# A change to a kernel

A Trainium2 kernel in raw Bass. Each change is traced through the code before it is run; then its result is given, and at the end why.

## The inputs

From the reference program:

~~~python
kernel_name = 'mk_gnn_resnorm_d2_gnn_r8_a1c2d4'
~~~

The reference program's inputs, by name, type and shape:

~~~text
x: float32 [6250, 128]
src: int32 [106250]
dst: int32 [106250]
edge_attr_128: float32 [106250, 128]
L0_gnn_W: float32 [256, 384]
L0_gnn_b: float32 [256]
L0_gnn_gamma: float32 [256]
L0_gnn_beta: float32 [256]
L1_gnn_W1: float32 [128, 64]
L1_gnn_b1: float32 [64]
L1_gnn_W2: float32 [64, 128]
L1_gnn_b2: float32 [128]
L1_gnn_gamma: float32 [128]
L1_gnn_beta: float32 [128]
~~~

## The kernel

This version passes the check below. Parts that the changes do not touch are left out, as marked.

~~~python
from contextlib import ExitStack
import concourse.bass as bass
from concourse import mybir
ALU = mybir.AluOpType
ACT = mybir.ActivationFunctionType
AX_X = mybir.AxisListType.X
F32 = mybir.dt.float32
BF16 = mybir.dt.bfloat16
I32 = mybir.dt.int32
I16 = mybir.dt.int16
F16 = mybir.dt.float16
PE_ENGINE = mybir.EngineType.PE
DVE_ENGINE = mybir.EngineType.DVE
SP_ENGINE = mybir.EngineType.SP
P = 128
N_NODES, N_EDGES, H = 6250, 106250, 128
# ... lines 17 to 25 left out
G = 8
SLOTS = -(-((N_EDGES + 2 * -(-BLOCKS // 2) * P) // P) // (2 * G)) * (2 * G)
N_GROUPS = SLOTS // G
# ... lines 29 to 35 left out
EARLY, EARLY_BLOCKS, EARLY_TILES = 34, 16, 300
PAIRS = -(-BLOCKS // 2)
KEYS = 2 * PAIRS
def wait(eng, semaphore, value):
    if not isinstance(value, int) or value > 0:
        eng.wait_ge(semaphore, value)
def settle(eng, turns):
    eng.sem_inc(turns, 1)
def groups(eng, front, back, n, slots, lag=1, head=None):
    def turn(g, s, use):
        if not isinstance(g, int) or g < n:
            front(g, s, use)
        if back is not None and not (isinstance(g, int) and g < lag):
            back(g - lag, (s - lag) % slots, use if s >= lag else use - 1)
    head = head or 2 * slots
    for g in range(head):
        turn(g, g % slots, g // slots + 1)
    with eng.Fori(head // slots, n // slots) as it:
        for s in range(slots):
            turn(slots * it + s, s, it + 1)
    if back is not None:
        for g in range(n, n + lag):
            turn(g, g % slots, g // slots + 1)
def build(nc, x, src, dst, edge, W, bias, gamma0, beta0, W1, b1, W2, b2, gamma1, beta1, out):
    ctx = ExitStack()
    with ctx:
        def sb(name, shape, dt):
            return ctx.enter_context(nc.sbuf_tensor(name, shape, dt))
        def sem(name):
            return ctx.enter_context(nc.semaphore(name))
# ... lines 66 to 70 left out
        early_d = nc.dram_tensor("early_d", (P, EARLY, G * (H + 1)), F32).ap()
# ... lines 72 to 93 left out
        arena = sb("arena", [P, ARENA], F32)
# ... lines 95 to 97 left out
        def tmp(shape, dt):
            n = 1
            for s in shape:
                n *= s
            words = n if dt in (F32, I32) else -(-n // 2)
            v = arena[:, cursor[0]:cursor[0] + words]
            cursor[0] += words
            assert cursor[0] <= ARENA, cursor[0]
            if dt != F32:
                v = v.bitcast(dt)
                if dt in (BF16, I16, F16):
                    v = v[:, 0:n]
            if len(shape) == 2:
                v = v.rearrange("p (a b) -> p a b", a=shape[0])
            elif len(shape) == 3:
                v = v.rearrange("p (a b c) -> p a b c", a=shape[0], b=shape[1])
            return v
        psum = ctx.enter_context(nc.psum_tensor("psum", [P, 8, 512], F32))
        def bank(i):
            return psum[:, i, :]
# ... lines 118 to 121 left out
        IN_SLOTS = 3
# ... lines 123 to 184 left out
        s_wt, s_we, s_xt, s_xe = sem("w_transposed"), sem("w_copied"), sem("x_transposed"), sem("x_copied")
# ... lines 186 to 215 left out
        with nc.Block() as block:
            @block.sync
            def _(sp):
# ... lines 219 to 228 left out
                def load(g, s):
                    sp.dma_start(e_buf[:, s, :, 0:H], edge_in[:, bass.ds(g * G_IN, G_IN), :]).then_inc(s_el[s], 16)
# ... lines 231 to 235 left out
                for b0 in range(0, BLOCKS, 7):
# ... lines 237 to 239 left out
                    for k in range(7):
                        sp.dma_start(rec_d[:, bass.ds(last[k], 1), :], zeros.unsqueeze(1)).then_inc(s_lz, 16)
# ... lines 242 to 257 left out
            def _(pool):
# ... lines 259 to 278 left out
                for ramp, first in ((iota256[:], 1), (iota1b[:], 1), (iota1h[:], 1), (iota_t[:, :, 0:TILE_RUN], 0)):
                    nc.gpsimd.iota(ramp, [[1, ramp.shape[1]]] if len(ramp.shape) == 2 else [[ramp.shape[2], ramp.shape[1]], [1, ramp.shape[2]]],
                                   base=first, channel_multiplier=0, allow_small_or_imprecise_dtypes=True).then_inc(s_const, 1)
# ... lines 282 to 285 left out
                def scatter(it1, s):
# ... lines 287 to 289 left out
                    for k in range(G_IN):
                        nc.gpsimd.indirect_dma_start(rec_rows, bass.IndirectOffsetOnAxis(e_idx[:, s, k:k + 1], 0),
# ... lines 292 to 302 left out
                nc.gpsimd.indirect_dma_start(rec_rows, bass.IndirectOffsetOnAxis(row_i[0:TAIL, T_IN:T_ALL], 0),
# ... lines 304 to 308 left out
            def _(act):
                act.wait_ge(s_wt, 1)
                nc.scalar.activation(wabT, bank(4), ACT.Copy).then_inc(s_we, 1)
                nc.scalar.activation(weT[:], bank(5)[:, 0:Z], ACT.Copy).then_inc(s_we, 1)
                def xt(b):
# ... lines 314 to 316 left out
                    nc.scalar.activation(xT[:, b % 2, :], x_bank(b), ACT.Copy).then_inc(s_xe, 1)
                def tables(b):
# ... lines 319 to 321 left out
                    nc.scalar.activation(b_f[:, b % 2, :], bank(4 + b % 2)[:, Z:2 * Z], ACT.Copy).then_inc(s_bc, 1)
                    nc.scalar.activation(aparts[:, b, 0, :], bank(4 + b % 2)[:, 0:Z], ACT.Copy).then_inc(s_p[0], 1)
                    act.wait_ge(s_m[0], b + 1)
                    nc.scalar.activation(aparts[:, b, 1, :], bank(4 + b % 2)[:, 0:Z], ACT.Copy).then_inc(s_p[1], 1)
# ... lines 326 to 328 left out
                    nc.scalar.activation(aparts[:, b, 2, :], bank(4 + b % 2)[:, 0:Z], ACT.Copy).then_inc(s_p[2], 1)
                    act.wait_ge(s_bc, b + 1)
                    act.dma_start(b_tab[b * P:(b + 1) * P, :], b_f[:, b % 2, :]).then_inc(s_bst[b % 2], 16)
                def fill(g, s, used):
# ... lines 333 to 335 left out
                    cols = bass.ds(g * G_IN, G_IN)
                    nc.scalar.activation(e_buf[:, s, :, H:H + 1].bitcast(I32).rearrange("p g a -> p (g a)"), dst_i[:, cols], ACT.Copy).then_inc(s_er[s], 1)
                    nc.scalar.activation(e_buf[:, s, :, H + 1:H + 2].rearrange("p g a -> p (g a)"), loc1[:, cols], ACT.Copy).then_inc(s_er[s], 1)
                    nc.scalar.activation(e_idx[:, s, :], row_i[:, cols], ACT.Copy).then_inc(s_er[s], 1)
# ... lines 340 to 349 left out
                first = g // IN_SLOTS
                act.wait_ge(s_dl0, 32)
                nc.scalar.activation(t_buf[:, H:H + 1].bitcast(I32), dst_i[:, T_IN:T_ALL], ACT.Copy).then_inc(s_tr, 1)
                nc.scalar.activation(t_buf[:, H + 1:H + 2], loc1[:, T_IN:T_ALL], ACT.Copy).then_inc(s_tr, 1)
                def distance(t, k):
                    if not isinstance(t, int) or t >= HOTS:
                        act.wait_ge(s_lane, t + (1 - HOTS))
                    nc.scalar.activation(off_lane[:, k % HOTS, :], iota1h[:], ACT.Square, bias=lane_f[:, bass.ds(t, 1)]).then_inc(s_off, 1)
                def lanes(b):
                    act.wait_ge(s_card, 5 * b + 5)
                    distance(b * G_IN, 0)
                    for k in range(G_IN):
# ... lines 362 to 364 left out
                        if not isinstance(b, int) or t >= HOTS:
                            act.wait_ge(s_list, t + (1 - HOTS))
                        act.wait_ge(s_off, t + 1)
                        for i, v in enumerate((v_a, v_b)):
                            last = nc.scalar.activation(hot_lane[:, k % HOTS, i, :], off_lane[:, k % HOTS, :], ACT.Relu, bias=v[:, bass.ds(t, 1)], scale=-2048.0)
                        last.then_inc(s_lane, 1)
                with act.Fori(first, FILLED) as it:
# ... lines 372 to 393 left out
            def _(dve):
# ... lines 395 to 399 left out
                def hot(dest, hi, b):
                    n = dest.shape[1]
                    return nc.vector.tensor_tensor(by_col(dest), hi[:, bass.ds(b * G_IN, G_IN)].unsqueeze(1).broadcast_to([P, n // G_IN, G_IN]),
# ... lines 403 to 427 left out
                def early_enough():
                    after(nc.vector.tensor_scalar(early_key, tend[:, PAIRS - 1:PAIRS], float(G * EARLY), None, ALU.is_ge))
# ... lines 430 to 503 left out
                def hots(t, s, used):
                    if used is not None:
                        dve.wait_ge(s_list, used)
                    nc.vector.tensor_scalar(hot_tile[:, s, :].rearrange("p (a b) -> p a b", b=TILE_RUN), iota_t[:, :, 0:TILE_RUN],
                                            tile_f[:, bass.ds(t, 1)], None, ALU.is_equal).then_inc(s_hot, 1)
                def places(b):
                    cols = bass.ds(b * G_IN, G_IN)
# ... lines 511 to 550 left out
                after(nc.vector.tensor_scalar(l1_idx[:, 0:G * EARLY], l1_idx[:, 0:G * EARLY], early_key, None, ALU.add))
            @block.tensor
            def _(pe):
# ... lines 554 to 560 left out
                def transpose(b):
                    if b >= 2:
                        pe.wait_ge(s_xe, b - 1)
                    nc.tensor.transpose(x_bank(b), x_sb[:, b, :], ident[:]).then_inc(s_xt, 1)
                def product(b):
                    if b + 1 < BLOCKS:
                        transpose(b + 1)
                    pe.wait_ge(s_xe, b + 1)
# ... lines 569 to 603 left out
                def running(upto, first):
                    sums = RUNNING[:, 0:upto.shape[1] // G_IN]
                    return nc.tensor.matmul(sums, onesb, by_col(upto)[:, :, G_IN - 1], start=first, stop=True, skip_group_check=True)
# ... lines 607 to 624 left out
                def rank_dst(b, first):
# ... lines 626 to 630 left out
                    running(upto_d, first).then_inc(s_rnd, 1)
# ... lines 632 to 642 left out
                pe.wait_ge(s_xe, BLOCKS)
# ... lines 644 to 652 left out
        YG, YS = 4, 4
        Y_GROUPS = SLOTS // YG
        rec = tmp([YS, YG, REC], F32)
        bg = tmp([YS, YG, Z], F32)
        zb = tmp([YS, YG, Z], F32)
        hot = tmp([YS, YG, P], BF16)
        hotT = tmp([YS, YG, P], BF16)
        eT = tmp([2, YG, P], F32)
        zt = tmp([YS, 2, YG * P], F32)
        sq_junk = tmp([2, YG * P], F32)
        sums = tmp([4, Y_GROUPS], F32)
        totals = tmp([4], F32)
        assert cursor[0] <= APARTS_AT, (cursor[0], APARTS_AT)
        CG, CS = 5, 4
        CHUNKS = Y_GROUPS // CG
        assert Y_GROUPS % CG == 0 and CHUNKS % CS == 0
        ZL_AT = ARENA - CS * CG * Z * YG * P // P
        zl = arena[:, ZL_AT:ARENA].rearrange("p (g h n) -> p g h n", h=2, n=YG * P)
        AHEAD = 3
        s_zl = [sem(f"z_loaded{i}") for i in range(CS)]
        def piece(j):
            at = (j + 1) % CS * CG
            return slice(at, at + CG)
        assert ZL_AT + CG * Z * YG >= APARTS_AT
        s_rl = [sem(f"rec_loaded{i}") for i in range(YS)]
        s_bg = [sem(f"b_gathered{i}") for i in range(YS)]
        s_zs = [sem(f"z_stored{i}") for i in range(YS)]
# ... lines 680 to 684 left out
        with nc.Block() as block:
            @block.sync
            def _(sp):
# ... lines 688 to 690 left out
                def load(g, s, use):
                    wait(sp, s_bg[s], (use - 1) * (16 * YG))
# ... lines 693 to 696 left out
                    sp.dma_start(rec[:, s, :, :], rec_d[:, bass.ds(g * YG, YG), :]).then_inc(s_rl[s], 16)
                groups(sp, load, None, Y_GROUPS, YS)
                sp.wait_ge(s_zp, 2 * Y_GROUPS)
                for s in range(YS):
                    sp.wait_ge(s_zs[s], 16 * len(range(s, AHEAD * CG, YS)))
                for j in range(AHEAD):
                    sp.dma_start(zl[:, piece(j), :, :].rearrange("p g h n -> p g (h n)"), z_d[:, j * CG:(j + 1) * CG, :]).then_inc(s_zl[j], 16)
            @block.gpsimd
            def _(pool):
                def gather(g, s, use):
# ... lines 707 to 709 left out
                    for k in range(YG):
                        nc.gpsimd.indirect_dma_start(bg[:, s, k, :], None, b_tab,
                                                     bass.IndirectOffsetOnAxis(rec[:, s, k, H:H + 1].bitcast(I32), 0)).then_inc(s_bg[s], 16)
                groups(pool, gather, None, Y_GROUPS, YS)
                for s in range(YS):
                    pool.wait_ge(s_bg[s], (Y_GROUPS // YS) * 16 * YG)
            @block.vector
            def _(dve):
                def hots(g, s, use):
                    wait(dve, s_rl[s], use * 16)
                    wait(dve, s_oht, g - 3)
                    for k in range(YG):
                        last = nc.vector.tensor_scalar(hot[:, s, k, :], iota1b[:], rec[:, s, k, H + 1:H + 2], None, ALU.is_equal)
                    last.then_inc(s_oh, 1)
                def add(g, s, use):
                    wait(dve, s_bg[s], use * (16 * YG))
# ... lines 726 to 730 left out
                def behind(g, s, use):
                    wait(dve, s_et, g + 1)
                    wait(dve, s_zp, 2 * g - 2)
                    nc.vector.tensor_copy(eT[:, s % 2, :, :].rearrange("p g n -> p (g n)"), bank(1)).then_inc(s_ee, 1)
                    if not (isinstance(g, int) and g == 0):
                        add(g - 1, (s - 1) % YS, use if s >= 1 else use - 1)
                groups(dve, hots, behind, Y_GROUPS, YS)
                add(Y_GROUPS - 1, (Y_GROUPS - 1) % YS, (Y_GROUPS - 1) // YS + 1)
                n = [0]
                def after(ins):
                    n[0] += 1
                    ins.then_inc(s_fc, 1)
                    dve.wait_ge(s_fc, n[0])
                dve.wait_ge(s_gb, 32)
                dve.wait_ge(s_zc, 2 * Y_GROUPS)
                dve.wait_ge(s_sq, 2 * Y_GROUPS)
                mean, ex2, var = stat[:, 8:10], stat[:, 10:12], stat[:, 12:14]
                after(nc.vector.tensor_reduce(totals, sums, op=ALU.add, axis=AX_X))
                after(nc.vector.tensor_scalar(mean, totals[:, 0:2], 1.0 / N_EDGES, None, ALU.mult))
                after(nc.vector.tensor_scalar(ex2, totals[:, 2:4], 1.0 / N_EDGES, None, ALU.mult))
                after(nc.vector.tensor_tensor(var, mean, mean, ALU.mult))
                after(nc.vector.tensor_tensor(var, ex2, var, ALU.subtract))
                after(nc.vector.tensor_scalar(var, var, 0.0, BN_EPS, ALU.max, ALU.add))
                dve.wait_ge(s_fin, 1)
                after(nc.vector.reciprocal(ex2, var))
                after(nc.vector.tensor_tensor(bn_s, ex2, stat[:, 4:6], ALU.mult))
                after(nc.vector.tensor_tensor(mean, mean, bn_s, ALU.mult))
                after(nc.vector.tensor_tensor(bn_t, stat[:, 6:8], mean, ALU.subtract))
                after(nc.vector.tensor_scalar(stat[:, 4:5], bn_s[:, 1:2], -1.0, None, ALU.mult))
                after(nc.vector.tensor_scalar(stat[:, 5:6], bn_t[:, 1:2], -1.0, None, ALU.mult))
                after(nc.vector.memset(stat[:, 6:7], 2.0 ** -64))
            @block.scalar
            def _(act):
                def copies(g, s, use):
                    wait(act, s_rl[s], use * 16)
                    nc.scalar.activation(srcloc[:, bass.ds(g * YG, YG)], rec[:, s, :, H + 1:H + 2].rearrange("p g a -> p (g a)"), ACT.Copy).then_inc(s_sl, 1)
                    wait(act, s_oht, g + 1)
                    wait(act, s_zp, 2 * g - 6)
                    nc.scalar.activation(hotT[:, s, :, :].rearrange("p g n -> p (g n)"), bank(0).bitcast(BF16)[:, 0:YG * P], ACT.Copy).then_inc(s_ohe, 1)
                def keep(g, s, use):
                    wait(act, s_zs[s], (use - 1) * 16)
                    for h in range(2):
                        wait(act, s_zt, 2 * g + (h + 1))
                        nc.scalar.activation(zt[:, s, h, :], zt_bank(s, h), ACT.Copy, accum_out=sums[:, h, bass.ds(g, 1)]).then_inc(s_zc, 1)
                    for h in range(2):
                        wait(act, s_zc, 2 * g + (h + 1))
                        wait(act, s_sq, 2 * g + (h - 1))
# ... lines 778 to 785 stand in the diff
            def _(pe):
                def transposes(g, s, use):
                    wait(pe, s_oh, g + 1)
                    wait(pe, s_ohe, g)
                    for k in range(YG):
                        last = nc.tensor.transpose(bank(0).bitcast(BF16)[:, k * P:(k + 1) * P], hot[:, s, k, :], identb[:])
                    last.then_inc(s_oht, 1)
                    wait(pe, s_rl[s], use * 16)
                    wait(pe, s_ee, g)
                    for k in range(YG):
                        last = nc.tensor.transpose(bank(1)[:, k * P:(k + 1) * P], rec[:, s, k, 0:H], ident[:])
                    last.then_inc(s_et, 1)
                def product(g, s, use):
                    _, blocks = nc.values_load_multi_w_load_instructions(
                        blk_row[0:1, 0, bass.ds(g * YG, YG)], engines=[PE_ENGINE], min_val=0, max_val=BLOCKS - 1,
                        skip_runtime_bounds_check_because="the ids are clamped when made")
                    wait(pe, s_ohe, g + 1)
                    wait(pe, s_ee, g + 1)
                    for q in range(2):
                        wait(pe, s_za, 2 * g + (q - 1))
                        for a in range(2):
                            k = 2 * q + a
                            zp = bank(3 + q % 2)[:, a * Z:(a + 1) * Z]
                            nc.tensor.matmul(zp, eT[:, s % 2, k, :], weT[:], start=True, stop=False)
                            for part in range(3):
                                rhs = aparts[:, bass.ds(blocks[k], 1), part, :].rearrange("p a z -> p (a z)")
                                last = nc.tensor.matmul(zp, hotT[:, s, k, :], rhs, start=False, stop=(part == 2))
                        last.then_inc(s_zp, 1)
                def turn_over(g, s, use):
                    for h in range(2):
                        wait(pe, s_zc, 2 * g + (h - 3))
                        if h == 0:
                            wait(pe, s_za, 2 * g + 2)
                        for k in range(YG):
                            last = nc.tensor.transpose(zt_bank(s, h)[:, k * P:(k + 1) * P], zb[:, s, k, h * H:(h + 1) * H], ident[:])
                        last.then_inc(s_zt, 1)
                def behind(g, s, use):
                    product(g, s, use)
                    if not (isinstance(g, int) and g == 0):
                        turn_over(g - 1, (s - 1) % YS, use if s >= 1 else use - 1)
                groups(pe, transposes, behind, Y_GROUPS, YS)
                turn_over(Y_GROUPS - 1, (Y_GROUPS - 1) % YS, (Y_GROUPS - 1) // YS + 1)
        fresh()
        agg = tmp([BLOCKS + 3, H], F32)
        x_ring = tmp([2, G, H + 1], F32)
# ... lines 831 to 837 stand in the diff
            sem(n) for n in ("sigmoid", "one_less_sigmoid", "v_scaled", "logs", "softplus", "messageT", "hot32",
                             "message_transposed", "message_copied", "segment_product", "segment_added", "zero_weights"))
        PAUSE = EARLY_TILES // (CG * YG) // CS + 1
        assert EARLY_TILES == (PAUSE * CS - 1) * CG * YG
        def chunks(eng, step, pause=None, after_steps=0):
            for c in range(CS):
                step(c, c, 0)
            with eng.Fori(1, PAUSE) as it:
                for j in range(CS):
                    step(CS * it + j, j, it)
            if pause is not None:
                for j in range(after_steps):
                    step(CS * PAUSE + j, j, PAUSE)
                pause()
                for j in range(after_steps, CS if after_steps else 0):
                    step(CS * PAUSE + j, j, PAUSE)
            with eng.Fori(PAUSE + (1 if after_steps else 0), CHUNKS // CS) as it:
                for j in range(CS):
                    step(CS * it + j, j, it)
        def chunk_half(j, h):
            return zl[:, piece(j), h, :]
        def ring(j, g):
            return (CG * j + g) % 4
        fresh(after_ring)
        x1 = tmp([BLOCKS, H + 1], F32)
        norms = []
        def norm_arrays():
            norms.append([tmp([BLOCKS], F32) for _ in range(6)] + [tmp([BLOCKS, 6], F32), tmp([BLOCKS, 2], F32)])
        norm_arrays()
        xb = tmp([2, G, H + 1], F32)
        gi = tmp([4, G], I32)
        agg1 = tmp([2 * PAIRS, H + 1], F32)
        enh = tmp([BLOCKS, H], F32)
        scr0 = enh
        x1b = tmp([BLOCKS, H], F32)
        hT = tmp([2, 512], F32)
        w1s = tmp([64], F32)
        b1s = tmp([1], F32)
        fresh(BLOCKS * H)
        gb = tmp([2, H], F32)
        w2s = tmp([H], F32)
        assert cursor[0] <= (BLOCKS + 3) * H
        s_xs = sem("x1_stored")
        eps = stat[:, 14:15]
# ... lines 882 to 886 left out
        class Norm:
# ... lines 888 to 897 left out
                for b in BY_DVE[i]:
                    last = nc.vector.bn_aggr(self.two[:, b, :], self.six[:, b, :])
                last.then_inc(self.dve, 1)
            def dve_root(self, i):
                nc.vector.wait_ge(self.act, 5 * i + 5)
                nc.vector.reciprocal(self.root[:, PARTS[i]], self.deviation[:, PARTS[i]]).then_inc(self.inverted, 1)
                nc.vector.wait_ge(self.inverted, 2 * i + 1)
                a = span(BY_ACT[i])
                nc.vector.tensor_tensor(self.less_scaled[:, a], self.less_mean[:, a], self.root[:, a], ALU.mult).then_inc(self.inverted, 1)
            def act_stats(self, i, y, junk):
                a = span(BY_ACT[i])
                for b in BY_ACT[i]:
                    last = nc.scalar.activation(junk[:, b, :], y[:, b, 0:H], ACT.Copy, accum_out=self.total[:, b:b + 1])
                last.then_inc(self.act, 1)
                nc.scalar.wait_ge(self.act, 5 * i + 1)
                nc.scalar.activation(self.less_mean[:, a], self.total[:, a], ACT.Copy, scale=-1.0 / H).then_inc(self.act, 1)
                nc.scalar.wait_ge(self.act, 5 * i + 2)
                for b in BY_ACT[i]:
                    last = nc.scalar.activation(junk[:, b, :], y[:, b, 0:H], ACT.Square, bias=self.less_mean[:, b:b + 1],
                                                accum_out=self.squares[:, b:b + 1])
                last.then_inc(self.act, 1)
            def act_root(self, i):
                d, a = span(BY_DVE[i]), span(BY_ACT[i])
                nc.scalar.wait_ge(self.act, 5 * i + 3)
                nc.scalar.activation(self.deviation[:, a], self.squares[:, a], ACT.Sqrt, bias=eps, scale=1.0 / H).then_inc(self.act, 1)
                nc.scalar.wait_ge(self.dve, 2 * i + 2)
                nc.scalar.activation(self.deviation[:, d], self.two[:, d, 1:2].rearrange("p b a -> p (b a)"), ACT.Sqrt, bias=eps).then_inc(self.act, 1)
            def dve_scale(self, i, y, dest, written):
                for b in BY_DVE[i]:
                    last = nc.vector.tensor_scalar(dest[:, b, 0:H], y[:, b, 0:H], self.two[:, b, 0:1], self.root[:, b:b + 1], ALU.subtract, ALU.mult)
                last.then_inc(written, 1)
            def act_scale(self, i, y, dest, written):
                nc.scalar.wait_ge(self.inverted, 2 * i + 2)
                for b in BY_ACT[i]:
                    last = nc.scalar.activation(dest[:, b, 0:H], y[:, b, 0:H], ACT.Identity, bias=self.less_scaled[:, b:b + 1], scale=self.root[:, b:b + 1])
                last.then_inc(written, 1)
        norm0 = Norm("norm0", norms[0])
        s_x1w, s_x1a, s_t1, s_t1c = sem("x1_by_dve"), sem("x1_by_act"), sem("x1_transposed"), sem("x1T_copied")
        CH = [(b, min(4, BLOCKS - b)) for b in range(0, BLOCKS, 4)]
        x1T = agg
        s_eps = sem("eps_made")
        flat = x_sb[:].rearrange("p b f -> p (b f)")
        x1e = flat[:, 0:EARLY_BLOCKS * (H + 1)].rearrange("p (b f) -> p b f", f=H + 1)
        x_ring2 = flat[:, 0:2 * G * (H + 1)].rearrange("p (s k f) -> p s k f", s=2, k=G)
# ... lines 942 to 954 stand in the diff
        s_xb2 = [sem(f"early_loaded{i}") for i in range(2)]
        s_gi, s_hg, s_sg, s_fg = sem("list_columns"), sem("hot_by_dst"), sem("average_product"), sem("average_added")
        s_m1, s_m1c, s_m2, s_m2c = (sem(n) for n in ("mlp1", "mlp1_relu", "mlp2", "mlp2_copied"))
        s_xb, s_h1 = sem("x1_and_beta"), sem("h_row_of_ones")
        HEAD = 4
        DIRECT = N_GROUPS - EARLY
        ROUNDS = EARLY // 2
        RING = 6
        assert 4 * HEAD >= len(CH) + 2 and EARLY % 2 == 0 and DIRECT >= 4 * ROUNDS and 6 * G % RING == 0
        def first_tile(kind, n):
            return n * G if kind == "early" else n * G + EARLY * G
        def turns(eng, step):
            def round_of(i):
                before = (6 * i - 1, 5, "direct", 4 * i - 1)
                order = (("early", 2 * i, 0, i + 1), ("direct", 4 * i, 0, i + 1), ("direct", 4 * i + 1, 1, i + 1),
                         ("early", 2 * i + 1, 1, i + 1), ("direct", 4 * i + 2, 2, i + 1), ("direct", 4 * i + 3, 3, i + 1))
                for place, (kind, n, s, use) in enumerate(order):
                    step(6 * i + place, place, kind, n, s, use, None if isinstance(i, int) and i == 0 and place == 0 else before)
                    before = (6 * i + place, place, kind, n)
            for i in range(HEAD):
                round_of(i)
            with eng.Fori(HEAD, ROUNDS) as it:
                round_of(it)
            before = (6 * ROUNDS - 1, 5, "direct", 4 * ROUNDS - 1)
            for j, n in enumerate(range(4 * ROUNDS, DIRECT)):
                step(6 * ROUNDS + j, j, "direct", n, n % XS, n // XS + 1, before)
                before = (6 * ROUNDS + j, j, "direct", n)
        with nc.Block() as block:
            @block.sync
            def _(sp):
# ... lines 985 to 990 stand in the diff
                def store_early():
                    sp.wait_ge(s_x1e, 1)
                    sp.dma_start(x1_tab[ROWS:ROWS + EARLY_BLOCKS * P, :].rearrange("(b p) f -> p b f", p=P), x1e).then_inc(s_xs, 16)
                chunks(sp, load, store_early, CS - 1)
                for i, part in enumerate(PARTS):
                    sp.wait_ge(s_x1w, i + 1)
                    sp.wait_ge(s_x1a, i + 1)
                    sp.dma_start(x1_tab[0:ROWS, :].rearrange("(b p) f -> p b f", p=P)[:, part, :], x1[:, part, :]).then_inc(s_xs, 16)
                sp.wait_ge(s_fl, CHUNKS * CG + 2)
                sp.dma_start(w1s, W1).then_inc(s_wl, 16)
                sp.dma_start(w2s[0:64, :], W2).then_inc(s_wl, 16)
                sp.dma_start(w2s[64:65, :], b2.rearrange("(a n) -> a n", a=1)).then_inc(s_wl, 16)
                with nc.allow_non_contiguous_dma(reason="a column, once"):
                    sp.dma_start(b1s[0:64, :], b1.rearrange("(p a) -> p a", a=1)).then_inc(s_wl, 16)
# ... lines 1005 to 1011 stand in the diff
                sp.wait_ge(s_wl, 16 * 6)
            @block.gpsimd
            def _(pool):
                nc.gpsimd.memset(eps, LN_EPS).then_inc(s_eps, 1)
# ... lines 1016 to 1035 stand in the diff
                pool.wait_ge(s_xs, 48)
                settle(pool, s_turn)
                def gather(n, s, use):
                    wait(pool, s_gi, n + 1)
                    if s < 2:
                        wait(pool, s_sg, 24 * (2 * use) + (8 * s - 80))
                    else:
                        wait(pool, s_sg, 24 * (2 * use) + (8 * s - 72))
                    settle(pool, s_turn)
                    rows(s)
                groups(pool, gather, None, 4 * ROUNDS, XS, head=XS)
                for n in range(4 * ROUNDS, DIRECT):
                    pool.wait_ge(s_gi, n + 1)
                    before = n - XS
                    pool.wait_ge(s_sg, 8 * (3 * (before // 2) + 2 + before % 2 if before < 4 * ROUNDS else 2 * ROUNDS + before + 1))
                    rows(n % XS)
            @block.scalar
            def _(act):
                def copies(c, j):
# ... lines 1055 to 1068 stand in the diff
                            copies(c - 2, (j - 2) % CS)
                    for i in range(2):
                        v = chunk_half(j + i, 1)
                        wait(act, s_q, c + (i + 1))
                        nc.scalar.activation(v, v, ACT.Identity, bias=bn_t[:, 1:2], scale=bn_s[:, 1:2]).then_inc(s_v, 1)
                    for i in range(2):
                        nc.scalar.activation(ex[:, i, :, :], ex[:, i, :, :], ACT.Ln, bias=stat[:, 6:7]).then_inc(s_lg, 1)
                        if i == 0 and not first:
                            copies(c - 1, (j - 1) % CS)
                for c in range(0, CS, 2):
                    pair(c, c, 0)
                with act.Fori(1, CHUNKS // CS) as it:
                    for j in range(0, CS, 2):
                        pair(CS * it + j, j, it)
                for c in (CHUNKS - 2, CHUNKS - 1):
                    copies(c, c % CS)
                act.wait_ge(s_fl, CHUNKS * CG + 2)
                act.wait_ge(s_eps, 1)
                norm0.act_stats(0, agg, scr0)
                norm0.act_root(0)
                norm0.act_stats(1, agg, scr0)
                norm0.act_root(1)
                for i in range(2):
                    norm0.act_scale(i, agg, x1, s_x1a)
                act.wait_ge(s_xs, 16)
                for c, (b0, nb) in enumerate(CH):
                    act.wait_ge(s_t1, c + 1)
                    nc.scalar.activation(x1T[:, b0:b0 + nb, :].rearrange("p b n -> p (b n)"), bank(c % 2)[:, 0:nb * P], ACT.Copy).then_inc(s_t1c, 1)
                def columns(n, s, use):
                    if not (isinstance(n, int) and n < XS):
                        act.wait_ge(s_xe[s], (use - 1) * (16 * G) + EARLY_IN[s])
                    nc.scalar.activation(gi[:, s, :], l1_idx[:, bass.ds(n * G + EARLY * G, G)], ACT.Copy).then_inc(s_gi, 1)
                    if not isinstance(n, int):
                        return
                    if 1 <= n <= len(CH):
                        relu(n - 1)
                    if 2 <= n <= len(CH) + 1:
                        enhanced(n - 2)
                def relu(c):
                    nb = CH[c][1]
                    act.wait_ge(s_m1, c + 1)
                    if c >= 2:
                        act.wait_ge(s_m2, c - 1)
                    nc.scalar.activation(hT[0:64, c % 2, 0:nb * P], bank(6)[0:64, 0:nb * P], ACT.Relu, bias=b1s[0:64, :]).then_inc(s_m1c, 1)
                def enhanced(c):
                    b0, nb = CH[c]
                    act.wait_ge(s_m2, c + 1)
                    nc.scalar.activation(enh[:, b0:b0 + nb, :].rearrange("p b n -> p (b n)"), bank(7)[:, 0:nb * P], ACT.Copy, scale=ALPHA).then_inc(s_m2c, 1)
                groups(act, columns, None, DIRECT, XS, head=4 * HEAD)
            @block.vector
            def _(dve):
                def adds(c):
                    _, firsts = nc.values_load_multi_w_load_instructions(
                        blk_row[0:1, 0, :].rearrange("a (g k) -> a g k", k=YG)[:, bass.ds(c * CG, CG), 0], engines=[DVE_ENGINE], min_val=0, max_val=BLOCKS - 1,
                        skip_runtime_bounds_check_because="the ids are clamped when made")
                    return firsts
                def add(c, j, g, first):
                    n, r = c * CG + g, ring(j, g)
                    wait(dve, s_sc, n + 1)
                    wait(dve, s_fl, n + 2)
                    dest = agg[:, bass.ds(first, YG), :].rearrange("p a f -> p (a f)")
                    nc.vector.tensor_tensor(dest, bank(4 + r), dest, ALU.add).then_inc(s_fl, 1)
                def hots(c, g):
                    wait(dve, s_sc, c * CG + (g - CG + 1))
                    for k in range(YG):
                        t = (c * CG + g) * YG + k
                        last = nc.vector.tensor_scalar(hotf[:, g, k, :], iota1, srcloc[:, bass.ds(t, 1)], None, ALU.is_equal)
                    last.then_inc(s_hf, 1)
                def step(c, j, it):
# ... lines 1138 to 1144 left out
                    before = not (isinstance(c, int) and c == 0)
                    if before:
                        firsts = adds(c - 1)
                    for g in range(CG):
# ... lines 1149 to 1160 left out
                def normalise_early():
                    dve.wait_ge(s_fl, EARLY_TILES // YG + 2)
# ... lines 1163 to 1182 left out
                for g in range(CG):
                    add(CHUNKS - 1, (CHUNKS - 1) % CS, g, firsts[g])
                dve.wait_ge(s_fl, CHUNKS * CG + 2)
# ... lines 1186 to 1192 left out
                def pairs_of(kind, n):
                    _, pairs = nc.values_load_multi_w_load_instructions(
                        blk_row[0:1, 1, bass.ds(first_tile(kind, n), G)], engines=[DVE_ENGINE], min_val=0, max_val=PAIRS - 1,
                        skip_runtime_bounds_check_because="the ids are clamped when made")
                    return pairs
                def pair_add(u, place, k, pair):
                    wait(dve, s_sg, 8 * u + (k + 1))
                    wait(dve, s_fg, 8 * u + (k + 1))
                    dest = agg1.rearrange("p (c h) f -> p c (h f)", h=2)[:, bass.ds(pair, 1), :].rearrange("p a f -> p (a f)")
                    nc.vector.tensor_tensor(dest, bank((8 * place + k) % RING)[:, 0:2 * (H + 1)], dest, ALU.add).then_inc(s_fg, 1)
                def hots_and_adds(u, place, kind, n, s, use, before):
                    if before is not None:
                        pairs = pairs_of(*before[2:])
                    wait(dve, s_sg, 8 * u - 8)
                    for k in range(G):
                        t = first_tile(kind, n) + k
                        last = nc.vector.tensor_scalar(hotg[:, place % 2, k, :], iota256[:], l1_loc[:, bass.ds(t, 1)], None, ALU.is_equal)
                        if before is not None:
                            if k == G - 1:
                                last.then_inc(s_hg, 1)
                            pair_add(*before[0:2], k, pairs[k])
                    if before is None:
                        last.then_inc(s_hg, 1)
                dve.sem_inc(s_fg, 1)
                nc.vector.memset(hT[64:65, :, :], 1.0).then_inc(s_h1, 1)
                dve.wait_ge(s_wl, 16 * 6)
                nc.vector.tensor_tensor(x1b, x1[:, :, 0:H], gb[:, 1, :].unsqueeze(1).broadcast_to([P, BLOCKS, H]), ALU.add).then_inc(s_xb, 1)
                turns(dve, hots_and_adds)
                pairs = pairs_of("direct", DIRECT - 1)
                for k in range(G):
                    pair_add(2 * ROUNDS + DIRECT - 1, DIRECT - 1 - 4 * ROUNDS, k, pairs[k])
            @block.tensor
            def _(pe):
                def back(c, j, g):
                    n, r = c * CG + g, ring(j, g)
                    if g == 0:
                        pe.wait_ge(s_msgT, c + 1)
                    wait(pe, s_mc, n - 3)
                    for k in range(YG):
                        last = nc.tensor.transpose(bank(r)[:, k * P:(k + 1) * P], zl[:, piece(j).start + g, 0, k * P:(k + 1) * P], ident[:])
                    last.then_inc(s_mt, 1)
                def segment(c, j, g):
                    n, r = c * CG + g, ring(j, g)
                    _, window = nc.values_load_multi_w_load_instructions(
                        blk_row[0:1, 2, bass.ds(n * YG, YG)], engines=[PE_ENGINE], min_val=0, max_val=YG - 1,
                        skip_runtime_bounds_check_because="every block has a tile, so four tiles in a row lie in four blocks in a row")
                    wait(pe, s_fl, n - 1)
                    nc.tensor.matmul(bank(4 + r), zerob, identb[:].unsqueeze(1).broadcast_to([P, YG, P]), start=True, stop=False, skip_group_check=True)
                    wait(pe, s_mc, n + 1)
# ... lines 1242 to 1251 stand in the diff
                        if g >= LAG:
                            segment(c, j, g - LAG)
                        elif not (isinstance(c, int) and c == 0):
                            segment(c - 1, (j - 1) % CS, g - LAG + CG)
                pe.wait_ge(s_zw, 1)
                chunks(pe, step)
                for g in range(CG - LAG, CG):
                    segment(CHUNKS - 1, (CHUNKS - 1) % CS, g)
                for c, (b0, nb) in enumerate(CH):
                    pe.wait_ge(s_x1w, 1 if b0 + nb <= PARTS[0].stop else 2)
                    pe.wait_ge(s_x1a, 1 if b0 + nb <= PARTS[0].stop else 2)
                    if c >= 2:
                        pe.wait_ge(s_t1c, c - 1)
                    for k in range(nb):
                        last = nc.tensor.transpose(bank(c % 2)[:, k * P:(k + 1) * P], x1[:, b0 + k, 0:H], ident[:])
                    last.then_inc(s_t1, 1)
                def mlp1(c):
                    b0, nb = CH[c]
                    if c >= 1:
                        pe.wait_ge(s_m1c, c)
                    nc.tensor.matmul(bank(6)[0:64, 0:nb * P], w1s, x1T[:, b0:b0 + nb, :].rearrange("p b n -> p (b n)"),
                                     start=True, stop=True).then_inc(s_m1, 1)
                def mlp2(c):
                    nb = CH[c][1]
                    pe.wait_ge(s_m1c, c + 1)
                    if c >= 1:
                        pe.wait_ge(s_m2c, c)
                    for k in range(nb):
                        last = nc.tensor.matmul(bank(7)[:, k * P:(k + 1) * P], hT[0:65, c % 2, k * P:(k + 1) * P], w2s[0:65, :], start=True, stop=True)
                    last.then_inc(s_m2, 1)
                def product(u, place, kind, n, s, use, before):
                    if kind == "direct" and isinstance(n, int) and n < len(CH):
                        mlp1(n)
                    if kind == "direct" and isinstance(n, int) and 1 <= n <= len(CH):
                        mlp2(n - 1)
                    wait(pe, s_hg, u + 1)
                    if kind == "early":
                        wait(pe, s_xb2[s], use * 16)
                    else:
                        wait(pe, s_xe[s], use * (16 * G) + EARLY_IN[s])
                    rows = xb[:, s, :, :] if kind == "early" else ring_slot(s)
                    for k in range(G):
                        wait(pe, s_fg, 8 * u + (k + 2 - RING))
# ... lines 1295 to 1399 left out
~~~

## The check

Each version is built for the chip and then run in the instruction-level simulator with its race detector on. The run must end, and the outputs must be finite and agree with the reference within bounds. A version can fail by a data race, a semaphore race, a deadlock, NaN or inf, wrong values, a read of memory that it has not written, or a refusal by the build. The simulator fills memory that was never written with NaN and refuses most reads of bytes that still belong to an earlier tile.

## Change 1, to the kernel above

~~~diff
--- before.py
+++ after.py
@@ -778,8 +778,6 @@
                         nc.scalar.activation(sq_junk[:, h, :], zt[:, s, h, :], ACT.Square, accum_out=sums[:, 2 + h, bass.ds(g, 1)]).then_inc(s_sq, 1)
                     act.dma_start(z_d[:, bass.ds(g, 1), :], zt[:, s, :, :].rearrange("p h n -> p (h n)").unsqueeze(1)).then_inc(s_zs[s], 16)
                 groups(act, copies, keep, Y_GROUPS, YS, lag=3)
-                for s in range(YS):
-                    act.wait_ge(s_zs[s], (Y_GROUPS // YS) * 16)
                 act.wait_ge(s_fc, 6)
                 nc.scalar.activation(stat[:, 12:14], stat[:, 12:14], ACT.Sqrt).then_inc(s_fin, 1)
             @block.tensor
@@ -831,7 +829,7 @@
         after_ring = cursor[0]
         ex = tmp([2, CG, YG * P], F32)
         hotf = tmp([CG, YG, P], F32)
-        msg = tmp([4, YG * P], F32)
+        msg = tmp([CG, YG * P], F32)
         zerob = tmp([P], BF16)
         assert cursor[0] <= ZL_AT
         (s_sig, s_q, s_v, s_lg, s_spl, s_msgT, s_hf, s_mt, s_mc, s_sc, s_fl, s_zw) = (
@@ -942,13 +940,15 @@
         XS = 4
         def ring_slot(s):
             return x_ring[:, s, :, :] if s < 2 else x_ring2[:, s - 2, :, :]
+        def ring_half(i):
+            return x_ring if i == 0 else x_ring2
         rest = flat[:, EARLY_BLOCKS * (H + 1):]
         six = rest[:, 0:EARLY_BLOCKS * 6].rearrange("p (b f) -> p b f", f=6)
         two = rest[:, EARLY_BLOCKS * 6:EARLY_BLOCKS * 8].rearrange("p (b f) -> p b f", f=2)
         ve, re, te = (rest[:, EARLY_BLOCKS * i:EARLY_BLOCKS * (i + 1)] for i in (8, 9, 10))
         s_ek, s_x1e = sem("early_chain"), sem("early_x1")
         s_xe = [sem(f"x1_gathered{i}") for i in range(XS)]
-        s_be = [sem(f"early_stored{i}") for i in range(XS)]
+        s_be = [sem(f"early_stored{i}") for i in range(2)]
         EARLY_IN = [len(range(i, EARLY, XS)) * (16 * G) for i in range(XS)]
         s_wl = sem("w12_loaded")
         hotg = flat[:, BLOCKS * H - 4 * G * P:].rearrange("p (s k n) -> p s k n", s=2, k=G)
@@ -985,6 +985,9 @@
                 def load(c, j, it):
                     if isinstance(c, int) and c < AHEAD:
                         return
+                    if isinstance(c, int) and c == AHEAD:
+                        for s in range(YS):
+                            sp.wait_ge(s_zs[s], (Y_GROUPS // YS) * 16)
                     wait(sp, s_mt, CG * c - CG * (CS - 1))
                     settle(sp, s_sp_turn)
                     sp.dma_start(zl[:, piece(j), :, :].rearrange("p g h n -> p g (h n)"), z_d[:, bass.ds(c * CG, CG), :]).then_inc(s_zl[j], 16)
@@ -1005,7 +1008,7 @@
                 for i, v in enumerate((gamma1, beta1)):
                     sp.dma_start(gb[:, i, :], v.rearrange("(a n) -> a n", a=1).broadcast_to([P, H])).then_inc(s_wl, 16)
                 for n in range(EARLY):
-                    sp.wait_ge(s_be[n % XS], (n // XS + 1) * 16)
+                    sp.wait_ge(s_be[n // 2 % 2], (n // 4 + 1) * 16)
                     if n >= 2:
                         sp.wait_ge(s_sg, 24 * n - 40)
                     sp.dma_start(xb[:, n % 2, :, :].rearrange("p k f -> p (k f)"), early_d[:, n, :]).then_inc(s_xb2[n % 2], 16)
@@ -1016,20 +1019,22 @@
                 ready = nc.gpsimd.value_load(need[0:1, 0:1], min_val=16, max_val=48)
                 pool.wait_ge(s_xs, ready)
                 settle(pool, s_turn)
-                def keep(g):
-                    pool.wait_ge(s_xe[g % XS], (g // XS + 1) * (16 * G))
-                    pool.dma_start(early_d[:, g, :], ring_slot(g % XS).rearrange("p k f -> p (k f)")).then_inc(s_be[g % XS], 16)
+                def keep(q):
+                    for g in (2 * q, 2 * q + 1):
+                        pool.wait_ge(s_xe[g % XS], (g // XS + 1) * (16 * G))
+                    pool.dma_start(early_d[:, 2 * q:2 * q + 2, :].rearrange("p g c -> p (g c)"),
+                                   ring_half(q % 2).rearrange("p s k f -> p (s k f)")).then_inc(s_be[q % 2], 16)
                 for g in range(EARLY):
-                    if g >= XS:
-                        pool.wait_ge(s_be[g % XS], g // XS * 16)
+                    if g >= XS and g % 2 == 0:
+                        pool.wait_ge(s_be[g // 2 % 2], g // XS * 16)
                     for k in range(G):
                         nc.gpsimd.indirect_dma_start(ring_slot(g % XS)[:, k, :], None, x1_tab,
                                                      bass.IndirectOffsetOnAxis(l1_idx[:, g * G + k:g * G + k + 1], 0)).then_inc(s_xe[g % XS], 16)
-                    if g >= 1:
-                        keep(g - 1)
-                keep(EARLY - 1)
-                for i in range(XS):
-                    pool.wait_ge(s_be[i], len(range(i, EARLY, XS)) * 16)
+                    if g >= 2 and g % 2 == 0:
+                        keep(g // 2 - 1)
+                keep(EARLY // 2 - 1)
+                for i in range(2):
+                    pool.wait_ge(s_be[i], len(range(i, EARLY // 2, 2)) * 16)
                 def rows(s):
                     for k in range(G):
                         nc.gpsimd.indirect_dma_start(ring_slot(s)[:, k, :], None, x1_tab, bass.IndirectOffsetOnAxis(gi[:, s, k:k + 1], 0)).then_inc(s_xe[s], 16)
@@ -1055,14 +1060,17 @@
                     for g in range(CG):
                         n, r = c * CG + g, ring(j, g)
                         wait(act, s_mt, n + 1)
-                        wait(act, s_sc, n - 3)
-                        nc.scalar.activation(msg[:, r, :], bank(r), ACT.Copy).then_inc(s_mc, 1)
+                        wait(act, s_sc, n - 4)
+                        nc.scalar.activation(msg[:, g, :], bank(r), ACT.Copy).then_inc(s_mc, 1)
                 def pair(c, j, it):
                     first = isinstance(c, int) and c == 0
                     for i in range(2):
                         wait(act, s_zl[j + i], it * 16 + 16)
                         u, v = chunk_half(j + i, 0), chunk_half(j + i, 1)
                         nc.scalar.activation(u, u, ACT.Sigmoid, bias=bn_t[:, 0:1], scale=bn_s[:, 0:1]).then_inc(s_sig, 1)
+                        if first and i == 0:
+                            for s in range(YS):
+                                act.wait_ge(s_zs[s], (Y_GROUPS // YS) * 16)
                         wait(act, s_spl, c + (i - 1))
                         nc.scalar.activation(ex[:, i, :, :], v, ACT.Sigmoid, bias=stat[:, 5:6], scale=stat[:, 4:5]).then_inc(s_q, 1)
                         if i == 0 and not first:
@@ -1242,10 +1250,10 @@
                     wait(pe, s_hf, n + 1)
                     slots = bank(4 + r).rearrange("p (w n) -> p w n", n=P)
                     for k in range(YG):
-                        last = nc.tensor.matmul(slots[:, bass.ds(window[k], 1), :].rearrange("p a n -> p (a n)"), hotf[:, g, k, :], msg[:, r, k * P:(k + 1) * P],
+                        last = nc.tensor.matmul(slots[:, bass.ds(window[k], 1), :].rearrange("p a n -> p (a n)"), hotf[:, g, k, :], msg[:, g, k * P:(k + 1) * P],
                                                 start=False, stop=(k == YG - 1), skip_group_check=True)
                     last.then_inc(s_sc, 1)
-                LAG = 3
+                LAG = 4
                 def step(c, j, it):
                     for g in range(CG):
                         back(c, j, g)
~~~

### Trace

1. The hunks, in order.
 - Block two, scalar: the four final waits `act.wait_ge(s_zs[s], (Y_GROUPS // YS) * 16)` go.
 - `msg` grows from 4 to CG = 5 slots, which moves `zerob`.
 - `ring_half` is new, and `s_be` shrinks to 2 semaphores.
 - SP `load` gains the `s_zs` waits at c == AHEAD, and the early reload waits on `s_be[n // 2 % 2]`.
 - Pool `keep` stores two groups in one DMA.
 - ACT `copies` writes `msg[:, g]` after `s_sc` n-4, and `pair` gains the `s_zs` waits.
 - PE reads `msg[:, g]`, and LAG goes from 3 to 4.

2. Removed waits. They covered DMA reads of `zt` and writes of `z_d`. Constants: SLOTS = 880, Y_GROUPS = 220, so each slot has 55 stores and the final value is 880. `keep` waits `(use - 1) * 16` before reusing a slot, so one store is in flight per semaphore. Block two's SP still waits `16 * len(range(s, AHEAD * CG, YS))` for chunks 0..2. For c = 3 and later, SP waits 880 on all four before its first load, and later loads follow on the same queue. `z_d` is therefore written before it is read.

3. Which new writes reach `zt` while the last four stores (g = 216..219) may still read it? Taking REC = 130 and both layouts from offset 0 (the lines for `fresh` and REC are left out), `zt` lies near words 13344..17440. In block three, `agg` is 6656 words for 49 blocks, `x_ring` ends at 8720, `ex` is 8720..13840, `hotf` 13840..16400 and `msg` 16400..18960. So `ex`, `hotf` and `msg` overlap `zt`.
 - `ex`: its first write is the second Sigmoid of `pair`, after the added 880 waits on the same engine. The first Sigmoid writes `u`, in `zl` at or above ZL_AT, which the old assert puts above 18512.
 - `msg`: ACT writes it later on that same queue.
 - `hotf`: DVE writes it in `hots(0, g)`, whose `s_sc` wait is zero or below. A wait on ACT's progress can order it. The seven lines that open `step` are left out. The message for the chunk needs `s_lg`, which ACT raises after its `s_zs` waits; if it stands there, `hotf` is ordered. No printed line shows `hots` going first.

4. Does the old code say where the message is made? With LAG 3, segment (c-1, 2) was issued after back (c, 0), which waits `s_msgT` c+1. `hots(c, 2)` waits `s_sc` 5c-2, which includes segment (c-1, 2). So DVE had to raise `s_msgT` for c before its g = 2 wait, or the old kernel would hang. With LAG 4, segment (c-1, 1) also follows back (c, 0), so the message must come before the g = 1 wait. The printed `for g` loop follows the seven hidden lines; a message at the head of `step` satisfies both. Only a message placed inside the loop at g = 1 or 2 would fail, and nothing printed shows that.

5. `msg` reuse. Tile group n uses slot n % 5. The copy waits `s_sc` ≥ n-4, so segments 0..n-5 are done. n = 4: wait 0, skipped, slot 4 fresh. n = 5: wait 1, segment 0 has read slot 0. n = 219: wait 215, segment 214 done. The PE reads `msg[:, g]` after `s_mc` ≥ n+1. Indices agree.

6. PE order. In a step, g = 4 runs segment (c, 0) and g = 0..3 run segments 1..4 of c-1; chunk 0 skips those. The epilogue is `range(CG - LAG, CG)` = 1..4 of chunk 43. Every segment runs once and in order. PSUM: back(n) waits `s_mc` n-3, so the copy of n-4 has left bank r; segment n waits `s_fl` n-1, and add n-4 waits for n-2 before its own increment reaches n-1, so bank 4+r is free. `hotf` is guarded by `s_sc` n-4. In these steps ACT and DVE share no bank.

7. Can the longer lag deadlock? In pair(c), copies(c-2) needs back (c-2, 4) and at most `s_sc` 5(c-2), meaning segment (c-3, 4), issued after back (c-2, 3). That back waits for the copy of (c-3, 4), done in the previous pair. copies(c-1) needs message c-1, whose Ln ended the previous pair. ACT's `s_spl` ≥ c for i = 1 needs DVE to finish step c-2, which needs segment (c-3, 4): met. Segment (c, 0) after back (c, 4) needs add (c-1, 1), which needs only segment (c-1, 1), already issued. At the pause, DVE wants 77 on `s_fl`: 75 adds, through chunk 14, which step 15 makes. No cycle.

8. Early stores. keep(q) waits for both gathers, `(g // XS + 1) * 128` each. `ring_half` is 2·8·129 = 2064 contiguous words, matching two `early_d` groups. Pool: g = 2 issues keep(0); g = 4 waits `s_be[0]` ≥ 16; g = 6 waits `s_be[1]` ≥ 16 after keep(1); g = 8 waits 32, after keep(2) at g = 6; g = 32 waits 128, after keep(14). Odd g refills the other half-slot behind the same wait. The last keep is 16; the totals are 9·16 and 8·16, as waited. Is a semaphore race possible? Store q+2 is issued only after store q's count, so one is in flight.

9. SP reload: n = 0 and 1 wait 16 on `s_be[0]`; n = 2 waits 16 on `s_be[1]`; n = 33 waits 9·16 on `s_be[0]`, the store of q = 16. All meet. The DMA is issued from Pool as before; the Trainium skill's DMA page says only the full increment means that data landed, and every wait is for a full multiple.

10. Space. `msg` adds 2 KiB below `assert cursor[0] <= ZL_AT`. The end moves from about 18512 to 19024 words; ARENA is left out, so the total cannot be closed. `zerob` moves onto old `sums`, last read in block two, and is still filled under its own name before `pe.wait_ge(s_zw, 1)`.

11. The counts close for the paired stores, five message slots and the lag. The riskiest new access is DVE's first `hotf` write over `zt`, ordered through ACT's added `s_zs` waits if the message heads the step; the unseen arena size is second. The forecast is a pass.

Verdict before the run: it passes the check (chance of passing: 77 in 100).

### Result

The version passed the check. It also gave the right result on a Trainium2 chip.

## Why change 1 passed

A near version failed with a data race:

~~~text
RaceCondition: Single-core race (core 0)
WRITE(arena) without proper synchronization with prior op READ(arena) that updates z_stored0 to 880, but this WRITE only waited on z_stored0 >= 864. The prior op is SDMA packets on HWDGE queue of Activation (qActDynamicHW) engines 0,1,2,3,4,5,6,7,8,9,10,11,12,13,14,15 (#265 on engine 0).
[cut]
~~~

From that version to this one:

~~~diff
--- before.py
+++ after.py
@@ -1069,4 +1069,7 @@
                         u, v = chunk_half(j + i, 0), chunk_half(j + i, 1)
                         nc.scalar.activation(u, u, ACT.Sigmoid, bias=bn_t[:, 0:1], scale=bn_s[:, 0:1]).then_inc(s_sig, 1)
+                        if first and i == 0:
+                            for s in range(YS):
+                                act.wait_ge(s_zs[s], (Y_GROUPS // YS) * 16)
                         wait(act, s_spl, c + (i - 1))
                         nc.scalar.activation(ex[:, i, :, :], v, ACT.Sigmoid, bias=stat[:, 5:6], scale=stat[:, 4:5]).then_inc(s_q, 1)
~~~

It holds because ACT now waits for the last `z_d` stores before it writes `ex`. The change removes ACT's four final `s_zs` waits from block two. In `keep`, ACT's last own wait on slot 0 is `(use - 1) * 16` = 54·16 = 864, while the 55th store ends at 880.

Taking REC = 130 and both layouts from word 0, `zt` slot 0 is 13344..14368. `ex` is 8720..13840, so its i = 1 half, 11280..13840, runs over that slot. `hotf`, 13840..16400, does too.

The added lines `if first and i == 0:` and `act.wait_ge(s_zs[s], (Y_GROUPS // YS) * 16)` wait for 880 on each of the four semaphores before the first `ex` Sigmoid; `msg` follows on the same queue.

The near version lacks exactly these lines. Its message gives a READ that raises `z_stored0` to 880 and an arena WRITE that waited only 864. The writer is not named: likely ACT's i = 1 Sigmoid into `ex`, or else a later write such as `hotf`. SP's own 880 waits stand in both versions, but they order only SP's loads from chunk 3 on and what waits for those loads, which is after the first `ex` writes.

The rule comes from the message and the Trainium skill's DMA page: only the full increment shows the transfer done, so 864 says nothing of the last store.

The trace in hindsight. Step 3 decided it: it found `zt` under `ex`, `hotf` and `msg` and closed `ex` with the added 880 waits. Step 4 has one line that is too strong: "Only a message placed inside the loop at g = 1 or 2 would fail". At g = 1 ahead of that trip's first blocking wait, `s_sc` 5c-3, it would not hang. It could still race: `hots(0, 0)` would then write `hotf` over `zt` slot 0 ahead of the message, ordered only if the left-out head of `step` has a wait that covers the last stores, such as one on ACT. Steps 3, 4 and 10 rest on left-out lines: the head of DVE's `step`, `fresh`, REC and ARENA. The pass settles those doubts: the message stands early enough, `hotf` is ordered, and the space suffices. Step 11 names `hotf` as riskiest, while the near message fits ACT's `ex` write at least as well.

To carry over. When a change moves or drops the final waits on stores out of a buffer whose space a later block reuses, check that each engine's first overlapping write follows the full count, not the count of the last reuse wait.
